# Placement of the tensor engine's wait for the eigenvector mix matrices in the second graph layer

A Trainium2 kernel in raw Bass, reviewed for correctness before it was run.

## The reference

~~~python
import numpy as np
import jax
import jax.numpy as jnp
def _softmax(x, axis=-1):
    return jax.nn.softmax(x, axis=axis)
def _gelu(x):
    return jax.nn.gelu(x, approximate=True)
def _silu(x):
    return jax.nn.silu(x)
def _sigmoid(x):
    return jax.nn.sigmoid(x)
def _layernorm(x, axis=-1, eps=1e-05):
    m = jnp.mean(x, axis=axis, keepdims=True)
    v = jnp.var(x, axis=axis, keepdims=True)
    return (x - m) / jnp.sqrt(v + eps)
def _scatter_add(tgt, idx, src, axis=0):
    return tgt.at[idx].add(src)
def _segment_sum(src, seg, n):
    return jax.ops.segment_sum(src, seg, n)
kernel_name = 'mk_adj_ffn_d2_adj_r2_ccca41'
def setup_inputs(seed: int=0):
    np.random.seed(seed)
    _w = jnp.asarray
    def _rec_inputs():
        import jax
        import jax.numpy as jnp
        _gk = jax.random.key(seed)
        x = -0.000125 + 0.9999 * jax.random.normal(jax.random.fold_in(_gk, 1), (128, 64, 128), jnp.float32)
        _a = jax.random.bernoulli(jax.random.fold_in(_gk, 2), 0.125, (64, 64))
        _a = jnp.logical_or(_a, jnp.swapaxes(_a, -1, -2))
        _a = jnp.logical_or(_a, jnp.eye(64, dtype=bool))
        _af = _a.astype(jnp.float32)
        _af = _af * jax.random.uniform(jax.random.fold_in(_gk, 3), (64, 64), jnp.float32, 0.05, 0.000488281)
        adj = _af
        return (x, adj)
    x, adj = _rec_inputs()
    def _L0_gnn_setup():
        import jax, jax.numpy as jnp
        import numpy as np
        B, T, D, H = (64, 1024, 128, 128)
        MAX_SKIP = 4
        def _lstm_last(Wih, Whh, bih, bhh, xs):
            N, _, Hd = xs.shape
            bias = bih + bhh
            def step(carry, x_t):
                h, c = carry
                g = x_t @ Wih.T + h @ Whh.T + bias
                i, f, gg, o = jnp.split(g, 4, axis=-1)
                c = jax.nn.sigmoid(f) * c + jax.nn.sigmoid(i) * jnp.tanh(gg)
                h = jax.nn.sigmoid(o) * jnp.tanh(c)
                return ((h, c), None)
            init = (jnp.zeros((N, Hd), xs.dtype), jnp.zeros((N, Hd), xs.dtype))
            (h_last, _), _ = jax.lax.scan(step, init, jnp.swapaxes(xs, 0, 1))
            return h_last
        key = jax.random.key(seed)
        ks = jax.random.split(key, 8)
        s = 0.05
        x = jax.random.normal(ks[0], (B, T, D), jnp.float32)
        adj = jax.random.uniform(ks[1], (T, T), jnp.float32) / T
        Wg0 = jax.random.normal(ks[2], (D, H), jnp.float32) * s
        bg0 = jnp.zeros((H,), jnp.float32)
        Wg1 = jax.random.normal(ks[3], (H, H), jnp.float32) * s
        bg1 = jnp.zeros((H,), jnp.float32)
        Wih = jax.random.normal(ks[4], (MAX_SKIP, 4 * H, H), jnp.float32) * s
        Whh = jax.random.normal(ks[5], (MAX_SKIP, 4 * H, H), jnp.float32) * s
        bih = jax.random.normal(ks[6], (MAX_SKIP, 4 * H), jnp.float32) * s
        bhh = jax.random.normal(ks[7], (MAX_SKIP, 4 * H), jnp.float32) * s
        return dict(x=x, adj=adj, Wg0=Wg0, bg0=bg0, Wg1=Wg1, bg1=bg1, Wih=Wih, Whh=Whh, bih=bih, bhh=bhh)
    _L0_gnn_all = _L0_gnn_setup()
    _L0_gnn_in = {k: v for k, v in _L0_gnn_all.items() if k in ('Wg0', 'bg0', 'Wg1', 'bg1', 'Wih', 'Whh', 'bih', 'bhh')}
    del _L0_gnn_all
    def _L0_ffn_setup():
        import jax, jax.numpy as jnp
        import numpy as np
        B, K, D = (256, 16, 128)
        E = 32
        H = int(D * 0.25)
        key = jax.random.key(seed)
        ks = jax.random.split(key, 7)
        d_rs = D ** (-0.5)
        h_rs = H ** (-0.5)
        x = jax.random.normal(ks[0], (B, K, D), dtype=jnp.float32)
        router_w = jax.random.uniform(ks[1], (E, D), jnp.float32, -d_rs, d_rs)
        router_b = jax.random.uniform(ks[2], (E,), jnp.float32, -d_rs, d_rs)
        W1 = jax.random.uniform(ks[3], (E, D, H), jnp.float32, -h_rs, h_rs)
        b1 = jax.random.uniform(ks[4], (E, H), jnp.float32, -h_rs, h_rs)
        W2 = jax.random.uniform(ks[5], (E, H, D), jnp.float32, -d_rs, d_rs)
        b2 = jax.random.uniform(ks[6], (E, D), jnp.float32, -d_rs, d_rs)
        return {'x': x, 'router_w': router_w, 'router_b': router_b, 'W1': W1, 'b1': b1, 'W2': W2, 'b2': b2}
    _L0_ffn_all = _L0_ffn_setup()
    _L0_ffn_in = {k: v for k, v in _L0_ffn_all.items() if k in ('router_w', 'router_b', 'W1', 'b1', 'W2', 'b2')}
    del _L0_ffn_all
    def _L1_gnn_setup():
        import jax, jax.numpy as jnp
        import numpy as np
        B, N, D_IN, HID, D_OUT = (64, 512, 128, 128, 128)
        key = jax.random.key(seed)
        kf, ka, kw1, kw2 = jax.random.split(key, 4)
        features = jax.random.normal(kf, (B, N, D_IN), dtype=jnp.float32)
        A = jax.random.uniform(ka, (N, N), dtype=jnp.float32)
        A = 0.5 * (A + A.T)
        lim1 = float(np.sqrt(6.0 / (D_IN + HID)))
        lim2 = float(np.sqrt(6.0 / (HID + D_OUT)))
        W1 = jax.random.uniform(kw1, (D_IN, HID), minval=-lim1, maxval=lim1, dtype=jnp.float32)
        b1 = jnp.zeros((HID,), jnp.float32)
        W2 = jax.random.uniform(kw2, (HID, D_OUT), minval=-lim2, maxval=lim2, dtype=jnp.float32)
        b2 = jnp.zeros((D_OUT,), jnp.float32)
        return {'features': features, 'A': A, 'W1': W1, 'b1': b1, 'W2': W2, 'b2': b2}
    _L1_gnn_all = _L1_gnn_setup()
    _L1_gnn_in = {k: v for k, v in _L1_gnn_all.items() if k in ('W1', 'b1', 'W2', 'b2')}
    del _L1_gnn_all
    def _L1_ffn_setup():
        import jax, jax.numpy as jnp
        import numpy as np
        TOP_K = 2
        key = jax.random.key(seed)
        ks = jax.random.split(key, 4)
        B, L, D, H, E = (8, 2048, 128, 512, 8)
        s = 0.02
        return {'x': jax.random.normal(ks[0], (B, L, D), jnp.float32), 'Wg': jax.random.normal(ks[1], (D, E), jnp.float32) * s, 'bg': jnp.zeros((E,), jnp.float32), 'W1': jax.random.normal(ks[2], (E, D, H), jnp.float32) * s, 'b1': jnp.zeros((E, H), jnp.float32), 'W2': jax.random.normal(ks[3], (E, H, D), jnp.float32) * s, 'b2': jnp.zeros((E, D), jnp.float32)}
    _L1_ffn_all = _L1_ffn_setup()
    _L1_ffn_in = {k: v for k, v in _L1_ffn_all.items() if k in ('Wg', 'bg', 'W1', 'b1', 'W2', 'b2')}
    del _L1_ffn_all
    return {'x': x, 'adj': adj, 'L0_gnn_Wg0': _L0_gnn_in['Wg0'], 'L0_gnn_bg0': _L0_gnn_in['bg0'], 'L0_gnn_Wg1': _L0_gnn_in['Wg1'], 'L0_gnn_bg1': _L0_gnn_in['bg1'], 'L0_gnn_Wih': _L0_gnn_in['Wih'], 'L0_gnn_Whh': _L0_gnn_in['Whh'], 'L0_gnn_bih': _L0_gnn_in['bih'], 'L0_gnn_bhh': _L0_gnn_in['bhh'], 'L0_ffn_router_w': _L0_ffn_in['router_w'], 'L0_ffn_router_b': _L0_ffn_in['router_b'], 'L0_ffn_W1': _L0_ffn_in['W1'], 'L0_ffn_b1': _L0_ffn_in['b1'], 'L0_ffn_W2': _L0_ffn_in['W2'], 'L0_ffn_b2': _L0_ffn_in['b2'], 'L1_gnn_W1': _L1_gnn_in['W1'], 'L1_gnn_b1': _L1_gnn_in['b1'], 'L1_gnn_W2': _L1_gnn_in['W2'], 'L1_gnn_b2': _L1_gnn_in['b2'], 'L1_ffn_Wg': _L1_ffn_in['Wg'], 'L1_ffn_bg': _L1_ffn_in['bg'], 'L1_ffn_W1': _L1_ffn_in['W1'], 'L1_ffn_b1': _L1_ffn_in['b1'], 'L1_ffn_W2': _L1_ffn_in['W2'], 'L1_ffn_b2': _L1_ffn_in['b2']}
def reference(x, adj, L0_gnn_Wg0, L0_gnn_bg0, L0_gnn_Wg1, L0_gnn_bg1, L0_gnn_Wih, L0_gnn_Whh, L0_gnn_bih, L0_gnn_bhh, L0_ffn_router_w, L0_ffn_router_b, L0_ffn_W1, L0_ffn_b1, L0_ffn_W2, L0_ffn_b2, L1_gnn_W1, L1_gnn_b1, L1_gnn_W2, L1_gnn_b2, L1_ffn_Wg, L1_ffn_bg, L1_ffn_W1, L1_ffn_b1, L1_ffn_W2, L1_ffn_b2):
    import jax
    import jax.numpy as jnp
    def _L0_gnn_ref(x, adj, Wg0, bg0, Wg1, bg1, Wih, Whh, bih, bhh):
        import jax, jax.numpy as jnp
        import numpy as np
        B, T, D, H = (64, 1024, 128, 128)
        MAX_SKIP = 4
        def _lstm_last(Wih, Whh, bih, bhh, xs):
            N, _, Hd = xs.shape
            bias = bih + bhh
            def step(carry, x_t):
                h, c = carry
                g = x_t @ Wih.T + h @ Whh.T + bias
                i, f, gg, o = jnp.split(g, 4, axis=-1)
                c = jax.nn.sigmoid(f) * c + jax.nn.sigmoid(i) * jnp.tanh(gg)
                h = jax.nn.sigmoid(o) * jnp.tanh(c)
                return ((h, c), None)
            init = (jnp.zeros((N, Hd), xs.dtype), jnp.zeros((N, Hd), xs.dtype))
            (h_last, _), _ = jax.lax.scan(step, init, jnp.swapaxes(xs, 0, 1))
            return h_last
        h = jax.nn.relu(jnp.einsum('ts,bsh->bth', adj, x @ Wg0 + bg0))
        h = jax.nn.relu(jnp.einsum('ts,bsh->bth', adj, h @ Wg1 + bg1))
        Bv, Tv, Hd = h.shape
        for p in range(1, MAX_SKIP + 1):
            nw = Tv // p
            wins = h[:, :nw * p, :].reshape(Bv * nw, p, Hd)
            last = _lstm_last(Wih[p - 1], Whh[p - 1], bih[p - 1], bhh[p - 1], wins)
            idx = jnp.arange(nw) * p + (p - 1)
            h = h.at[:, idx, :].set(last.reshape(Bv, nw, Hd))
        return h
    def _L0_ffn_ref(x, router_w, router_b, W1, b1, W2, b2):
        import jax, jax.numpy as jnp
        import numpy as np
        B, K, D = (256, 16, 128)
        E = 32
        H = int(D * 0.25)
        xf = x.reshape(-1, D)
        logits = xf @ router_w.T + router_b
        idx = jnp.argmax(logits, axis=-1)
        w1t = jnp.take(W1, idx, axis=0)
        h = jnp.einsum('nd,ndh->nh', xf, w1t) + jnp.take(b1, idx, axis=0)
        h = jax.nn.relu(h)
        w2t = jnp.take(W2, idx, axis=0)
        out = jnp.einsum('nh,nhd->nd', h, w2t) + jnp.take(b2, idx, axis=0)
        out = jax.nn.relu(out)
        return out.reshape(x.shape)
    def _L1_gnn_ref(features, A, W1, b1, W2, b2):
        import jax, jax.numpy as jnp
        import numpy as np
        B, N, D_IN, HID, D_OUT = (64, 512, 128, 128, 128)
        deg = jnp.sum(A, axis=0) + jnp.sum(A, axis=1) - jnp.diagonal(A)
        d_inv_sqrt = jnp.where(deg > 0, jax.lax.rsqrt(deg), 0.0)
        L = jnp.diag(deg) - A
        L_norm = d_inv_sqrt[:, None] * L * d_inv_sqrt[None, :]
        _, U = jnp.linalg.eigh(L_norm)
        agg = jnp.einsum('mn,bnd->bmd', U.T, features)
        h = jax.nn.relu(agg @ W1 + b1)
        out = h @ W2 + b2
        return jnp.einsum('nm,bmd->bnd', U, out)
    def _L1_ffn_ref(x, Wg, bg, W1, b1, W2, b2):
        import jax, jax.numpy as jnp
        import numpy as np
        TOP_K = 2
        B, L, D = x.shape
        E = W1.shape[0]
        xf = x.reshape(-1, D)
        gate_logits = xf @ Wg + bg
        top_w, top_i = jax.lax.top_k(gate_logits, TOP_K)
        top_w = jax.nn.softmax(top_w, axis=-1)
        w_dense = jnp.sum(jax.nn.one_hot(top_i, E, dtype=xf.dtype) * top_w[..., None], axis=1)
        out = jnp.zeros_like(xf)
        for e in range(E):
            h = jax.nn.gelu(xf @ W1[e] + b1[e], approximate=False)
            out = out + w_dense[:, e:e + 1] * (h @ W2[e] + b2[e])
        return out.reshape(B, L, D)
    x = x + _L0_gnn_ref(_layernorm(x, axis=-1), adj, L0_gnn_Wg0, L0_gnn_bg0, L0_gnn_Wg1, L0_gnn_bg1, L0_gnn_Wih, L0_gnn_Whh, L0_gnn_bih, L0_gnn_bhh)
    x = x + _L0_ffn_ref(_layernorm(x, axis=-1), L0_ffn_router_w, L0_ffn_router_b, L0_ffn_W1, L0_ffn_b1, L0_ffn_W2, L0_ffn_b2)
    x = x + _L1_gnn_ref(_layernorm(x, axis=-1), adj, L1_gnn_W1, L1_gnn_b1, L1_gnn_W2, L1_gnn_b2)
    x = x + _L1_ffn_ref(_layernorm(x, axis=-1), L1_ffn_Wg, L1_ffn_bg, L1_ffn_W1, L1_ffn_b1, L1_ffn_W2, L1_ffn_b2)
    return x
_drawn_inputs = setup_inputs
def setup_inputs(seed=0):
    import zlib
    import numpy as np
    out = dict(_drawn_inputs(seed))
    spreads = {'L0_gnn_bg0': (0.0, 0.8),
     'L0_gnn_bg1': (0.0, 0.748),
     'L1_gnn_b1': (0.0, 0.1),
     'L1_gnn_b2': (0.0, 0.1),
     'L1_ffn_bg': (0.0, 0.1),
     'L1_ffn_b1': (0.0, 0.568),
     'L1_ffn_b2': (0.0, 0.1)}
    factors = {'L0_gnn_Wg0': 8.0,
     'L0_gnn_Wg1': 7.66,
     'L0_gnn_Wih': 3.815,
     'L0_gnn_Whh': 4.927,
     'L0_ffn_b1': 3.698}
    for name, (base, spread) in spreads.items():
        noise = np.random.default_rng([zlib.crc32(name.encode()), seed]).standard_normal(out[name].shape)
        drawn = base * np.exp(spread * noise) if base else spread * noise
        out[name] = jnp.asarray(drawn.astype(out[name].dtype))
    for name, factor in factors.items():
        out[name] = (out[name] * factor).astype(out[name].dtype)
    return out
~~~

## The kernel before

This version passed the check below.

Parts that the change does not touch are left out, as marked.

~~~python
from contextlib import ExitStack
import concourse.bass as bass
from concourse import mybir
F32 = mybir.dt.float32
BF16 = mybir.dt.bfloat16
F32R = mybir.dt.float32r
I32 = mybir.dt.int32
ALU = mybir.AluOpType
ACT = mybir.ActivationFunctionType
AX = mybir.AxisListType
P = 128
D = 128
NODES = 64
BATCH = 128
TOK = BATCH * NODES
TILE = 512
NT = TOK // TILE
RING = 4
LAG = 3
GROUP = 4
SKIPS = 4
AFTER = 3
# ... lines 23 to 26 left out
EPS = 1e-5
SHIFTS = 24
PASSES = 6
PASSES_LSTM = 4
LEAF = 16
SWEEPS_LSTM, SWEEPS_FFN = 6, 5
BIG = 2.0 ** 100
# ... lines 34 to 47 left out
def build(nc, xT, adj, adjT, wg, bg0, bg1, wihT, whhT, bih, bhh, rwT, rb, f0w1, f0b1, f0w2, f0b2,
          g1w, g1b1, g1b2, wgate, bgate, f1w1, f1b1, f1w2, f1b2, outT):
    with ExitStack() as ctx:
        def sb(name, shape, dt=F32):
            return ctx.enter_context(nc.sbuf_tensor(name, shape, dt))
        def sem(name):
            return ctx.enter_context(nc.semaphore(name))
        X = sb("X", [P, TOK])
        with ExitStack() as first:
            Hh, WL, W11, W21, W10, W20 = (first.enter_context(nc.sbuf_tensor(name, shape, F32)) for name, shape in (
# ... lines 58 to 63 left out
        NXH, NXL = sb("NXH", [P, GROUP, TILE], F32R), sb("NXL", [P, GROUP, TILE], F32R)
        HIDH, HIDL = sb("HIDH", [P, RING, TILE], F32R), sb("HIDL", [P, RING, TILE], F32R)
        W21L = sb("W21L", [P, E1, C1, D], F32R)
        WG = sb("WG", [P, 2, D])
        BG = sb("BG", [P, 2, D])
        WIH, WHH = WL[:, 0], WL[:, 1]
        BL = sb("BL", [P, 2, SKIPS, 4])
        RW = sb("RW", [P, E0])
        RB = sb("RB", [P, E0])
# ... lines 73 to 77 left out
        WGATE = sb("WGATE", [P, E1])
        BGATE = sb("BGATE", [P, E1])
# ... lines 80 to 93 left out
        MIX_A = sb("MIX_A", [P, P])
        MIX_U = sb("MIX_U", [P, P])
        MIX_UT = sb("MIX_UT", [P, P])
        CX = sb("CX", [P, GROUP, TILE])
        SQ = sb("SQ", [P, GROUP, TILE])
        RS = sb("RS", [P, GROUP, TILE])
        NX = sb("NX", [P, GROUP, TILE])
        PS = ctx.enter_context(nc.psum_tensor("PS", [P, 8, TILE], F32))
        LG = sb("LG", [P, GROUP * 4, E0])
# ... lines 103 to 105 left out
        RSTD = sb("RSTD", [P, GROUP * 4])
        OHT = RS[0:E0, :, :]
# ... lines 108 to 112 left out
        WB, PR = SQ[:, 0:2, :], SQ[:, 2:4, :]
        BLS = sb("BLS", [P, SKIPS, 4])
        GT = (CX, SQ)
        CC, TC, HS = RS[:, 0:2, :], RS[:, 2:4, :], NX[:, 0:2, :]
# ... lines 117 to 119 left out
        ADJ = sb("ADJ", [NODES, NODES])
        ADJT = sb("ADJT", [NODES, NODES])
        mix_zero = sem("mix_zero")
        WLOADS = [
# ... lines 124 to 130 left out
        GLOADS = [(WG[:, :, :], wg), (BG[:, 0, :], bg0.partition_broadcast(P)), (BG[:, 1, :], bg1.partition_broadcast(P))]
        N_LOADS = len(WLOADS)
        G_LOADS = len(GLOADS) + 2
        AQ = sb("AQ", [NODES, 2 * NODES])
        COL = sb("COL", [NODES, 2])
        RHS = sb("RHS", [NODES, NODES + 1])
        ROWS = sb("ROWS", [NODES, NODES + 1])
        sc = sb("sc", [NODES, 24])
        VC = sb("VC", [NODES, 4])
        ROWT = sb("ROWT", [NODES, 3, NODES])
        NE2 = sb("NE2", [NODES, 2, NODES])
        TMP = sb("TMP", [NODES, 2, NODES])
        SCRATCH = sb("SCRATCH", [NODES, 15 * 3 * NODES])
        XB = SCRATCH[:, 0:NODES * SHIFTS].rearrange("p (i k) -> p i k", k=SHIFTS)
        LAM = sb("LAM", [NODES, SHIFTS])
        REC = sb("REC", [NODES, SHIFTS])
        ZZ = sb("ZZ", [NODES, 2, NODES])
        V6 = sb("V6", [NODES, 3, 2])
        AE = sb("AE", [NODES, 3])
        SC3 = sb("SC3", [NODES, 3, 3])
        lf = sb("lf", [NODES, 42, LEAF + 1])
        UU = sb("UU", [NODES, 2, NODES])
# ... lines 153 to 156 left out
        leaf_v, sturm_v = sem("leaf_v"), sem("sturm_v")
        mixes_ready, rows_read = sem("mixes_ready"), sem("rows_read")
        S = {}
        LN = "mean cent sq var sd rec spread norm "
# ... lines 161 to 166 left out
        L = {(p, n): sem(f"lstm{p}_{n}") for p in range(1, SKIPS + 1) for n in ("gate", "act", "fc", "ig", "c", "tc", "h")}
# ... lines 168 to 182 left out
        GATES = (0, 2, 1, 3)
# ... lines 184 to 189 left out
        def _(sp):
# ... lines 191 to 201 left out
            for dst, src in WLOADS:
                sp.dma_start(dst, src).then_inc(ld_w, 16)
            sp.wait_ge(mixes_ready, 1)
            for m, (mix, u) in enumerate(((MIX_U, 0), (MIX_UT, 1))):
                for r in range(2):
                    blk = slice(r * NODES, (r + 1) * NODES)
                    sp.dma_start(mix[blk, blk], UU[:, u, :]).then_inc(mixes_ready, 16)
            with sp.Fori(0, NT) as t:
                sp.wait_ge(S["f1", "out"], t + 1)
# ... lines 211 to 295 left out
        def _(dve):
# ... lines 297 to 402 left out
            DR, ER, EP = ROWT[:, 0, :], ROWT[:, 1, :], ROWT[:, 2, :]
# ... lines 404 to 618 left out
            CUTS = slice(LEAF - 1, 3 * LEAF, LEAF)
            BELOW = slice(LEAF, 3 * LEAF + 1, LEAF)
# ... lines 621 to 623 left out
            GM, EQ, CD, CU, ZD, ZU = (three(k) for k in range(9, 15))
# ... lines 625 to 712 left out
            ch(v.tensor_copy(UU[:, :, :], PS[0:NODES, 1, 0:2 * NODES].rearrange("p (a b) -> p a b", a=2)))
            v.nop().then_inc(mixes_ready, 1)
            dve.wait_ge(S["f0", "out"], 1)
            with dve.Fori(0, NT // GROUP) as g:
# ... lines 717 to 740 left out
            GATE = (
# ... lines 742 to 756 left out
            DEVIATION = (
# ... lines 758 to 766 left out
            WEIGHTS = (
# ... lines 768 to 815 left out
            CHUNKS = GROUP * E1 * C1
# ... lines 817 to 844 left out
        def _(act):
# ... lines 846 to 860 left out
                for t in tiles_at(n - 1, 7):
                    act.wait_ge(S["g0", "m2"], t + 1)
                    a(Hh[:, tok(t)], PS[:, 7, :], ACT.Relu).then_inc(S["g0", "out"], 1)
            def at(st, n, g, u=0, per=1):
                act.wait_ge(S[st, n], g * (GROUP * per) + u + 1)
            def squares(st, g):
                for u in range(GROUP):
                    at(st, "cent", g, u)
                    a(SQ[:, u, :], CX[:, u, :], ACT.Square).then_inc(S[st, "sq"], 1)
            def deviations(st, g):
                at(st, "var", g, GROUP - 1)
                a(RSTD[:, :], PS[:, 4, 0:GROUP * 4], ACT.Sqrt, bias=eps_c[:, 0:1]).then_inc(S[st, "sd"], 1)
            act.wait_ge(bl_sum, 1)
            for p in range(1, SKIPS + 1):
                windows, batches, pairs = plan(p)
                cols = windows * batches
                with act.Fori(0, pairs) as i:
                    for t in range(p):
                        for u in range(2):
                            n = i * (2 * p) + (2 * t + u)
                            if t:
                                act.wait_ge(L[p, "h"], n - 1)
                            for m, k in enumerate(GATES):
                                if k == 1 and t == 0:
                                    continue
                                per = i * (2 * (4 * p - 1)) + ((0 if t == 0 else 6 + 8 * (t - 1)) + u * (3 if t == 0 else 4))
                                act.wait_ge(L[p, "gate"], per + (m + 1 if t or m < 2 else m))
                                last = a(GT[u][:, k, 0:cols], PS[:, 4 * u + k, 0:cols], ACT.Tanh if k == 2 else ACT.Sigmoid,
                                         bias=BLS[:, p - 1, k:k + 1])
                            last.then_inc(L[p, "act"], 1)
                        for u in range(2):
                            n = i * (2 * p) + (2 * t + u)
                            act.wait_ge(L[p, "c"], n + 1)
                            a(TC[:, u, 0:cols], CC[:, u, 0:cols], ACT.Tanh).then_inc(L[p, "tc"], 1)
                    act.wait_ge(L[p, "h"], i * (2 * p) + 2 * p)
            with act.Fori(0, NT // GROUP) as g:
                squares("f0", g)
                deviations("f0", g)
                for u in range(GROUP):
                    at("f0", "ohT", g, u)
                    a(NOT0[:, tok(g * GROUP + u)], PS[0:E0, 4 + u, :], ACT.Copy, scale=-1.0, bias=1.0)\
                        .then_inc(S["f0", "nots"], 1)
            nc.scalar.nop().then_inc(S["f0", "bank"], GROUP)
            act.wait_ge(S["f0", "nots"], NT)
            with act.Fori(0, NT // GROUP) as g:
                for u in range(GROUP):
                    a(OHT[:, u, :], NOT0[:, tok(g * GROUP + u)], ACT.Copy, scale=-1.0, bias=1.0)\
                        .then_inc(S["f0", "flags"], 1)
                for k in range(GROUP * C0 + AFTER):
                    if k < GROUP * C0:
                        at("f0", "hid", g, k, C0)
                        if k >= 4:
                            at("f0", "o", g, k - 4, C0)
                        a(CX[:, k % 4, :], PS[:, k % 4, :], ACT.Relu, bias=B10[:, k % C0:k % C0 + 1])\
                            .then_inc(S["f0", "act"], 1)
                    if k >= C0 + AFTER - 1 and (k - AFTER + 1) % C0 == 0:
                        u = (k - AFTER + 1) // C0 - 1
                        at("f0", "fin", g, u)
                        at("f0", "room", g, u)
                        a(SQ[:, u, :], PS[:, 4 + u, :], ACT.Relu).then_inc(S["f0", "relu"], 1)
                        at("f0", "relu", g, u)
                        nc.scalar.nop().then_inc(S["f0", "bank"], 1)
            with act.Fori(0, NT // GROUP) as g:
                squares("g1", g)
                deviations("g1", g)
                for u in range(GROUP):
                    at("g1", "m1", g, u)
                    a(RS[:, u, :], PS[:, 4 + u, :], ACT.Relu, bias=G1B1[:, 0:1]).then_inc(S["g1", "g"], 1)
            CHUNKS = GROUP * E1 * C1
            def prepare(k, n, banks=(3, 3, 3, 3)):
                for u in range(GROUP):
                    if k == 11 * u + 2:
                        at("f1", "cent", n, u)
                        a(RS[:, u, :], CX[:, u, :], ACT.Square).then_inc(S["f1", "sq"], 1)
                    if k == 11 * u + 6:
                        at("f1", "var", n, u)
                        a(RSTD[:, 4 * u:4 * u + 4], PS[:, banks[u], 0:4], ACT.Copy).then_inc(S["f1", "vars"], 1)
                    if k == (98, 102, 106, 128)[u]:
                        at("f1", "norm", n, u)
                        a(NXH[:, u, :], CX[:, u, :], ACT.Copy).then_inc(S["f1", "nxh"], 1)
                if k == 84:
                    act.wait_ge(S["f1", "gap"], n + 1)
                    a(M16[:, 4, :], M16[:, 2, :], ACT.Tanh, scale=0.5).then_inc(S["f1", "sig"], 1)
            def main(g, n):
                for k in range(CHUNKS + 1):
                    if k < CHUNKS:
                        ke, e, c = k // C1, (k // C1) % E1, k % C1
                        if c == 0:
                            at("f1", "wb", g, ke, E1)
                            at("f1", "prod", g, ke, E1)
                            a(WB[:, e % 2, :], PS[:, 4 + e % 2, :], ACT.Copy).then_inc(S["f1", "wbs"], 1)
                        at("f1", "hid", g, k, E1 * C1)
                        if k >= RING:
                            at("f1", "used", g, k - RING, E1 * C1)
                        a(HIDH[:, k % RING, :], PS[:, k % 3, :], ACT.Gelu, bias=B11[:, e, c:c + 1])
                        a(NX[:, k % RING, :], PS[:, k % 3, :], ACT.Gelu, bias=B11[:, e, c:c + 1]).then_inc(S["f1", "act"], 1)
                    if n is not None:
                        prepare(k, n)
            act.wait_ge(S["f1", "split"], 4)
            for k in range(CHUNKS + 1):
                prepare(k, 0, (3, 4, 5, 6))
            with act.Fori(0, NT // GROUP - 1) as g:
                main(g, g + 1)
            main(NT // GROUP - 1, None)
        @block.tensor
        def _(pe):
            mm = nc.tensor.matmul
            A, QT, I64 = AQ[:, 0:NODES], AQ[:, NODES:], ident[0:NODES, 0:NODES]
            sq = [NODES, NODES]
            requests = [0]
            def asked():
                requests[0] += 1
                pe.wait_ge(eig_req, requests[0])
            def variance(out, squares):
                for q in range(TILE // P):
                    last = mm(out[:, q:q + 1], squares[:, q * P:(q + 1) * P], mean_w[:, 0:1], start=True, stop=True)
                return last
            def spread(out, u):
                for q in range(TILE // P):
                    b = 4 * u + q
                    last = mm(out[:, q * P:(q + 1) * P], RSTD[:, b:b + 1].broadcast_to([P, P]), ident[:, :],
                              start=True, stop=True)
                return last
            def used(n, t):
                if t:
                    pe.wait_ge(S["g0", n], t)
            def made(n, t):
                pe.wait_ge(S["g0", n], t + 1)
            def by_blocks(bank, src, weight, t, n):
                for q in range(TILE // P):
                    last = mm(PS[:, bank, q * P:(q + 1) * P], src[:, t % 4, q * P:(q + 1) * P], weight, start=True, stop=True)
                last.then_inc(S["g0", n], 1)
            def gnn_after_column(step):
                for t in tiles_at(step, 0):
                    used("sd", t)
                    mm(PS[:, 2, :], mean_w[:, :], X[:, tok(t)], start=True, stop=True).then_inc(S["g0", "mean"], 1)
                for t in tiles_at(step, 3):
                    made("rec", t)
                    used("norm", t)
                    spread(PS[:, 3, :], t % 4).then_inc(S["g0", "spread"], 1)
                for t in tiles_at(step, 5):
                    made("y1s", t)
                    used("g", t)
                    by_blocks(5, SQ, MIX_A[:, :], t, "m1")
            def gnn_after_reflector(step):
                for t in tiles_at(step, 1):
                    made("sq", t)
                    variance(PS[:, 2, 0:4], SQ[:, t % 4, :]).then_inc(S["g0", "var"], 1)
                for t in tiles_at(step, 3):
                    made("norm", t)
                    used("y1s", t)
                    by_blocks(4, NX, WG[:, 0, :], t, "y1")
                for t in tiles_at(step, 5):
                    made("g", t)
                    used("y2s", t)
                    by_blocks(6, RS, WG[:, 1, :], t, "y2")
                for t in tiles_at(step, 6):
                    made("y2s", t)
                    used("out", t)
                    by_blocks(7, SQ, MIX_A[:, :], t, "m2")
            asked()
            mm(PS[0:NODES, 0, 0:NODES], ones[0:NODES, 0:NODES], TMP[:, 1, :], start=True, stop=True).then_inc(eig_pe, 1)
            for i in range(NODES - 2):
                asked()
                mm(PS[0:NODES, 0, 0:NODES + 1], COL[:, 0:1].broadcast_to(sq), RHS[:, :], start=True, stop=True)\
                    .then_inc(eig_pe, 1)
                if i == 0:
                    pe.wait_ge(ld_x, 64)
                    pe.wait_ge(ld_g, 16 * G_LOADS)
                gnn_after_column(i)
                asked()
                mm(PS[0:NODES, 1, 0:2 * NODES], VC[:, 0:1].broadcast_to(sq), AQ[:, :], start=True, stop=True)
                mm(PS[0:NODES, 1, 2 * NODES:2 * NODES + 1], A, VC[:, 0:1], start=True, stop=True).then_inc(eig_pe, 1)
                gnn_after_reflector(i)
            asked()
            mm(PS[0:NODES, 0, 0:3 * NODES], ones[0:NODES, 0:NODES], ROWT[:, :, :], start=True, stop=True)\
                .then_inc(eig_pe, 1)
            def at(st, n, g, u=0, per=1):
                pe.wait_ge(S[st, n], g * (GROUP * per) + u + 1)
            def moments(st, g):
                for u in range(GROUP):
                    mm(PS[:, u, :], mean_w[:, :], X[:, tok(g * GROUP + u)], start=True, stop=True)\
                        .then_inc(S[st, "mean"], 1)
                for u in range(GROUP):
                    at(st, "sq", g, u)
                    variance(PS[:, 4, 4 * u:4 * u + 4], SQ[:, u, :]).then_inc(S[st, "var"], 1)
                pe.wait_ge(S[st, "rec"], g + 1)
                for u in range(GROUP):
                    spread(PS[:, 4 + u, :], u).then_inc(S[st, "spread"], 1)
            def by_tokens(st, g, src, ready, weight, bank, made):
                for u in range(GROUP):
                    at(st, ready, g, u)
                    for q in range(TILE // P):
                        last = mm(PS[:, bank + u, q * P:(q + 1) * P], src[:, u, q * P:(q + 1) * P], weight,
                                  start=True, stop=True)
                    last.then_inc(S[st, made], 1)
            def gnn(st, weights, mixes):
                with pe.Fori(0, NT // GROUP) as g:
                    moments(st, g)
                    by_tokens(st, g, NX, "norm", weights[:, 0, :], 0, "y1")
                    by_tokens(st, g, SQ, "y1s", mixes[0][:, :], 4, "m1")
                    by_tokens(st, g, RS, "g", weights[:, 1, :], 0, "y2")
                    by_tokens(st, g, SQ, "y2s", mixes[1][:, :], 4, "m2")
                    at(st, "out", g, GROUP - 1)
            pe.wait_ge(rows_read, 1)
            pe.wait_ge(S["g0", "out"], NT)
            pe.wait_ge(ld_w, 16 * N_LOADS)
            for p in range(1, SKIPS + 1):
                windows, batches, pairs = plan(p)
                if p > 1:
                    pe.wait_ge(L[p - 1, "h"], 2 * (p - 1) * plan(p - 1)[2])
                with pe.Fori(0, pairs) as i:
                    for t in range(p):
                        for u in range(2):
                            n = i * (2 * p) + (2 * t + u)
                            gates = [k for k in GATES if t or k != 1]
                            if t:
                                pe.wait_ge(L[p, "act"], n - 1)
                            for k in gates:
                                ins = mm(wide(PS[:, 4 * u + k, :], p), WIH[:, p - 1, k, :], window(p, i * 2 + u, t),
                                         start=True, stop=(t == 0))
                                if t == 0:
                                    ins.then_inc(L[p, "gate"], 1)
                            if t:
                                pe.wait_ge(L[p, "h"], n - 1)
                                for k in gates:
                                    mm(wide(PS[:, 4 * u + k, :], p), WHH[:, p - 1, k, :], wide(HS[:, u, :], p),
                                       start=False, stop=True).then_inc(L[p, "gate"], 1)
                    pe.wait_ge(L[p, "act"], i * (2 * p) + 2 * p)
            pe.wait_ge(L[SKIPS, "h"], 2 * SKIPS * plan(SKIPS)[2])
            with pe.Fori(0, NT // GROUP) as g:
                pe.wait_ge(S["f0", "res"], g * GROUP + GROUP)
                moments("f0", g)
                for u in range(GROUP):
                    at("f0", "norm", g, u)
                    for q in range(TILE // P):
                        last = mm(PS[:, u, q * E0:(q + 1) * E0], NX[:, u, q * P:(q + 1) * P], RW[:, :],
                                  start=True, stop=True)
                    last.then_inc(S["f0", "lg"], 1)
                pe.wait_ge(S["f0", "oh"], g + 1)
                for u in range(GROUP):
                    for q in range(TILE // P):
                        last = mm(PS[0:E0, 4 + u, q * P:(q + 1) * P], ONE0[:, 4 * u + q, :], ident[:, :],
                                  start=True, stop=True)
                    last.then_inc(S["f0", "ohT"], 1)
                pe.wait_ge(S["f0", "nots"], g * GROUP + GROUP)
            pe.wait_ge(S["f0", "kept"], NT)
            def experts(g):
                LAG = 2
                for k in range(GROUP * C0 + LAG):
                    if k < GROUP * C0:
                        u, c = k // C0, k % C0
                        if k >= 4:
                            at("f0", "act", g, k - 4, C0)
                        mm(PS[:, k % 4, :], W10[:, c, :], Hh[:, tok(g * GROUP + u)], start=True, stop=False)
                        mm(PS[:, k % 4, :], neg_sel[:, c, :], NOT0[:, tok(g * GROUP + u)], start=False, stop=True)\
                            .then_inc(S["f0", "hid"], 1)
                    if k >= LAG:
                        j = k - LAG
                        u, c = j // C0, j % C0
                        if c == 0:
                            at("f0", "bank", g, u)
                        at("f0", "act", g, j, C0)
                        mm(PS[:, 4 + u, :], W20[:, c, :], CX[:, j % 4, :], start=(c == 0), stop=False)\
                            .then_inc(S["f0", "o"], 1)
                        if c == C0 - 1:
                            at("f0", "flags", g, u)
                            mm(PS[:, 4 + u, :], B20[:, :], OHT[:, u, :], start=False, stop=True)\
                                .then_inc(S["f0", "fin"], 1)
            with pe.Fori(0, NT // GROUP - 1) as g:
                experts(g)
            asked()
            mm(PS[0:NODES, 0, 0:NODES], VC[:, 0:1].broadcast_to(sq), I64, start=True, stop=True).then_inc(eig_pe, 1)
            pe.wait_ge(rows_read, 2)
            experts(NT // GROUP - 1)
            pe.wait_ge(S["f0", "bank"], GROUP + NT)
            asked()
            mm(PS[0:NODES, 0, 0:NODES], ZZ[:, 0, :], I64, start=True, stop=True).then_inc(eig_pe, 1)
            asked()
            mm(PS[0:NODES, 1, 0:NODES], QT, ZZ[:, 1, :], start=True, stop=True)
            mm(PS[0:NODES, 1, NODES:2 * NODES], ZZ[:, 1, :], QT, start=True, stop=True).then_inc(eig_pe, 1)
            pe.wait_ge(S["f0", "out"], 1)
            pe.wait_ge(mixes_ready, 1 + 4 * 16)
            gnn("g1", G1W, (MIX_U, MIX_UT))
            CHUNKS = GROUP * E1 * C1
            def product(out, wh, wl, xh, xl, start, stop):
                mm(out, wh, xh, start=start, stop=False)
                mm(out, wl, xh, start=False, stop=False)
                return mm(out, wh, xl, start=False, stop=stop)
            def prepare(k, n, banks=(3, 3, 3, 3)):
                for u in range(GROUP):
                    if k == 11 * u:
                        if u and banks[u] == banks[u - 1]:
                            at("f1", "vars", n, u - 1)
                        mm(PS[:, banks[u], :], mean_w[:, :], X[:, tok(n * GROUP + u)], start=True, stop=True)\
                            .then_inc(S["f1", "mean"], 1)
                    if k == 11 * u + 7:
                        at("f1", "sq", n, u)
                        variance(PS[:, banks[u], 0:4], RS[:, u, :]).then_inc(S["f1", "var"], 1)
                    if k == 53 + 5 * u:
                        if u == 0:
                            pe.wait_ge(S["f1", "rec"], n + 1)
                        elif banks[u] == banks[u - 1]:
                            at("f1", "norm", n, u - 1)
                        spread(PS[:, banks[u], :], u).then_inc(S["f1", "spread"], 1)
                if k == 72:
                    at("f1", "norm", n, GROUP - 1)
                    for b in range(GROUP * 4):
                        last = mm(PS[:, 3, b * E1:(b + 1) * E1], CX[:, b // 4, (b % 4) * P:(b % 4 + 1) * P], WGATE[:, :],
                                  start=True, stop=True)
                    last.then_inc(S["f1", "lg"], 1)
                if k == CHUNKS - C1:
                    pe.wait_ge(S["f1", "w3"], n + 1)
                    for q in range(TILE // P):
                        last = mm(PS[:, 3, q * P:(q + 1) * P], GW3[:, q, :, :].rearrange("p u k -> p (u k)"), ident_b[:, :],
                                  start=True, stop=True)
                    last.then_inc(S["f1", "wT"], 1)
            def main(g, n):
                for k in range(CHUNKS + LAG):
                    if k < CHUNKS:
                        ke, u, e, c = k // C1, k // C1 // E1, (k // C1) % E1, k % C1
                        if k == 0:
                            pe.wait_ge(S["f1", "wTs"], g + 1)
                        if c == 0:
                            if ke >= 2:
                                at("f1", "wbs", g, ke - 2, E1)
                            mm(PS[:, 4 + e % 2, :], sel1[:, u, e, :], WT3[:, :], start=True, stop=True)\
                                .then_inc(S["f1", "wb"], 1)
                        if k % (E1 * C1) == 0:
                            at("f1", "nxl", g, u)
                        if k >= 3:
                            at("f1", "act", g, k - 3, E1 * C1)
                        cols = slice(c * P, (c + 1) * P)
                        product(PS[:, k % 3, :], W11H[:, e, cols], W11L[:, e, cols], NXH[:, u, :], NXL[:, u, :],
                                True, True).then_inc(S["f1", "hid"], 1)
                    if k >= LAG:
                        j = k - LAG
                        ke, e, c = j // C1, (j // C1) % E1, j % C1
                        if c == 0:
                            at("f1", "prod", g, ke, E1)
                        at("f1", "low", g, j, E1 * C1)
                        last = product(PS[:, 6 + e % 2, :], W21H[:, e, c, :], W21L[:, e, c, :],
                                       HIDH[:, j % RING, :], HIDL[:, j % RING, :], c == 0, c == C1 - 1)
                        last.then_inc(S["f1", "used"], 1)
                    if n is not None:
                        prepare(k, n)
            pe.wait_ge(S["f1", "split"], 4)
            for k in range(CHUNKS):
                prepare(k, 0, (3, 4, 5, 6))
            with pe.Fori(0, NT // GROUP - 1) as g:
                main(g, g + 1)
            main(NT // GROUP - 1, None)
def kernel(x, adj, L0_gnn_Wg0, L0_gnn_bg0, L0_gnn_Wg1, L0_gnn_bg1, L0_gnn_Wih, L0_gnn_Whh, L0_gnn_bih, L0_gnn_bhh,
           L0_ffn_router_w, L0_ffn_router_b, L0_ffn_W1, L0_ffn_b1, L0_ffn_W2, L0_ffn_b2, L1_gnn_W1, L1_gnn_b1,
           L1_gnn_W2, L1_gnn_b2, L1_ffn_Wg, L1_ffn_bg, L1_ffn_W1, L1_ffn_b1, L1_ffn_W2, L1_ffn_b2):
    import numpy as np
    import concourse.bacc as bacc
    from concourse.bass_utils import run_bass_kernel_spmd
    def n(a):
        return np.asarray(a)
    def lstm_w(w):
        return n(w).transpose(2, 0, 1).reshape(D, SKIPS, 4, D)
    def lstm_b(b):
        return n(b).reshape(SKIPS, 4, D).transpose(2, 0, 1)
    arrays = dict(
        xT=n(x).reshape(TOK, D).T, adj=n(adj), adjT=n(adj).T,
        wg=np.stack([n(L0_gnn_Wg0), n(L0_gnn_Wg1)], axis=1), bg0=n(L0_gnn_bg0), bg1=n(L0_gnn_bg1),
        wihT=lstm_w(L0_gnn_Wih), whhT=lstm_w(L0_gnn_Whh), bih=lstm_b(L0_gnn_bih), bhh=lstm_b(L0_gnn_bhh),
        rwT=n(L0_ffn_router_w).T, rb=n(L0_ffn_router_b),
        f0w1=n(L0_ffn_W1).transpose(1, 0, 2).reshape(D, C0, P),
        f0b1=n(L0_ffn_b1).reshape(C0, P).T,
        f0w2=n(L0_ffn_W2).reshape(C0, P, D).transpose(1, 0, 2), f0b2=n(L0_ffn_b2),
        g1w=np.stack([n(L1_gnn_W1), n(L1_gnn_W2)], axis=1), g1b1=n(L1_gnn_b1).reshape(D, 1), g1b2=n(L1_gnn_b2),
        wgate=n(L1_ffn_Wg), bgate=n(L1_ffn_bg),
        f1w1=n(L1_ffn_W1).transpose(1, 0, 2), f1b1=n(L1_ffn_b1).reshape(E1, C1, P).transpose(2, 0, 1),
        f1w2=n(L1_ffn_W2).reshape(E1, C1, P, D).transpose(2, 0, 1, 3), f1b2=n(L1_ffn_b2).T,
    )
    arrays = {k: np.ascontiguousarray(a) for k, a in arrays.items()}
    nc = bacc.Bacc("TRN2", target_bir_lowering=False, num_devices=1)
    args = [nc.dram_tensor(k, a.shape, mybir.dt.from_np(a.dtype), kind="ExternalInput").ap()
            for k, a in arrays.items()]
    args.append(nc.dram_tensor("outT", (D, TOK), F32, kind="ExternalOutput").ap())
    build(nc, *args)
    r = run_bass_kernel_spmd(nc, [arrays], core_ids=[0])
    return np.ascontiguousarray(r.results[0]["outT"].T).reshape(BATCH, NODES, D)
~~~

## The change

The second graph layer mixes nodes with MIX_U and MIX_UT, which are filled by DMA from the eigenvectors that the vector engine copies out of PSUM. The change moves the tensor engine's wait for those DMAs from before the layer to just before the first product that reads a mix matrix. The layernorm moments and the first weight product of the first group no longer wait for the four DMAs, so their latency is hidden behind useful matmuls. The wait stands inside the group loop with a constant value, so later trips pass it at once.

~~~diff
--- before.py
+++ after.py
@@ -1057,8 +1057,9 @@
             def gnn(st, weights, mixes):
                 with pe.Fori(0, NT // GROUP) as g:
                     moments(st, g)
                     by_tokens(st, g, NX, "norm", weights[:, 0, :], 0, "y1")
+                    pe.wait_ge(mixes_ready, 1 + 4 * 16)
                     by_tokens(st, g, SQ, "y1s", mixes[0][:, :], 4, "m1")
                     by_tokens(st, g, RS, "g", weights[:, 1, :], 0, "y2")
                     by_tokens(st, g, SQ, "y2s", mixes[1][:, :], 4, "m2")
                     at(st, "out", g, GROUP - 1)
@@ -1139,9 +1140,8 @@
             asked()
             mm(PS[0:NODES, 1, 0:NODES], QT, ZZ[:, 1, :], start=True, stop=True)
             mm(PS[0:NODES, 1, NODES:2 * NODES], ZZ[:, 1, :], QT, start=True, stop=True).then_inc(eig_pe, 1)
             pe.wait_ge(S["f0", "out"], 1)
-            pe.wait_ge(mixes_ready, 1 + 4 * 16)
             gnn("g1", G1W, (MIX_U, MIX_UT))
             CHUNKS = GROUP * E1 * C1
             def product(out, wh, wl, xh, xl, start, stop):
                 mm(out, wh, xh, start=start, stop=False)
~~~

## The check

The check is the build for the chip, then a run in the instruction-level simulator with its race detector on. The run must end, and the outputs must be finite and agree with the reference within bounds. The ways it can end:

A. it passes
B. a data race: two accesses to the same memory (SBUF, PSUM or DRAM) that nothing orders, a PSUM bank conflict among them
C. a semaphore race: a wait that different increments can meet, or an increment or clear that is not ordered with a wait and can change what the wait sees
D. deadlock or hang: instructions wait on each other for ever, whether the build finds the cycle, the simulator stops, or the run times out
E. NaN or inf turns up in an output or on the way
F. wrong values: finite, but they differ from the reference by more than the check allows
G. a read of memory that was never written or still holds another tile's data, or an access out of bounds
H. the build refuses the kernel: no space, an operand or instruction that the hardware rules do not allow, or a check of the builder such as low-precision accumulation
I. the chip stops the program with an error

## The review, before the run

**Readers of MIX_U and MIX_UT.** `mixes_ready` receives 1 from `v.nop().then_inc(mixes_ready, 1)` and 16 from each of four DMAs, 65 in all. `pe.wait_ge(mixes_ready, 1 + 4 * 16)` therefore asks for the full total. It stands before the "m1" product, and "m2" follows in program order. The data edge to both matrices is intact. The loop makes NT // GROUP = 4 trips; the semaphore stays at 65, so trips 1 to 3 pass immediately.

**Deadlock.** The PE reaches the new wait after waiting for "norm". The vector engine starts its g1 loop only after the `mixes_ready` nop, and SP needs only `sp.wait_ge(mixes_ready, 1)` before its DMAs. No cycle is visible.

**What else the old wait ordered.** The last eigen step writes PSUM bank 1: `mm(PS[0:NODES, 1, 0:NODES], QT, ZZ[:, 1, :], ...)` and its transpose into columns 64 to 127. The vector engine reads them with `ch(v.tensor_copy(UU[:, :, :], PS[0:NODES, 1, 0:2 * NODES]...))`, and only then raises `mixes_ready`. The old wait thus also told the PE that bank 1 had been read.

**The PE after the change.** After `.then_inc(eig_pe, 1)` the only wait left is `pe.wait_ge(S["f0", "out"], 1)`. Then `moments("g1", 0)` issues four mean matmuls without a wait: `mm(PS[:, u, :], mean_w[:, :], X[...])`. At u = 1 this overwrites all 128 partitions and 512 columns of bank 1, including the 64 × 128 block that the copy reads.

**Can "f0 out" order the two?** The vector engine itself executes `dve.wait_ge(S["f0", "out"], 1)` directly after the copy and the nop. An increment of its own meeting that wait would have to precede the copy. The ACT code shown never increments it. It reports the finished f0 residual, most likely from the pool engine, whose code is left out, and has no reason to follow the UU copy. The last `asked()` comes before the eigenvector matmuls, so it does not help. The "sq", "rec" and "norm" waits all come after the four mean writes.

**Timing.** The u = 0 mean matmul streams 512 fp32 columns into bank 0 first, while the copy is about 128 elements per partition. The copy will often finish first, so the values may come out right. That is luck, not order. The race detector needs an edge and finds none between the PE write and the vector read. If the copy were late, UU would hold means, or the two engines would meet in one bank and quadrant, which the Trainium skill's PSUM page describes as a collision error.

**Other banks in the first trip.**
- Bank 0: its eigen result was read before the vector engine could form `ZZ[:, 1, :]` and make the last request. Safe.
- Banks 2 and 3: their ACT readers are closed by `at("f0", "act", g, j, C0)` over all chunks. Safe.
- Banks 4 to 7: closed by `pe.wait_ge(S["f0", "bank"], GROUP + NT)`, 4 + 16 = 20. Safe.
- "y1" writes banks 0 to 3 only after "norm", which follows the UU copy in vector order. Safe.
- Later trips start after `at(st, "out", g, GROUP - 1)`. Safe.

**X, shapes, numerics.** X is complete at "f0 out". No operand, shape, dtype or start flag changes. There is no new uninitialised read, and nothing for the build to refuse.

**Least trust.** The first-trip mean matmul at u = 1 into `PS[:, 1, :]` against the copy into UU. A wait for `mixes_ready` ≥ 1 before `moments` would restore the order and still hide the DMAs.

Chances: A 6%, B 87%, C 2%, D 1%, E 0.5%, F 2%, G 1%, H 0.3%, I 0.2%.

Forecast: B.

## The result

The version failed with a data race.

~~~text
PsumBankConflict: PSUM bank conflict (core 0): PE WRITE(PS) and the earlier DVE READ(PS) both use PSUM bank 1, partitions 0-31, and nothing orders them: the earlier instruction is DVE instruction #6078 and engine PE is only synchronized with DVE instructions through #6077. Two engines may not access one 2048-byte PSUM bank within the same 32-partition quadrant at the same time, reads included and whether or not their bytes overlap (here partitions 0-63 on DVE and 0-127 on PE): the bank is one single-ported RAM per partition and the hardware does not arbitrate. On trn2 the NEFF runs to completion and NRT reports TRAINIUM_NC_ERROR_TYPE_PSUM_COLLISION (NRT_EXEC_COMPLETED_WITH_ERR, code 1004), a colliding read can return corrupted data and a colliding Activation or DVE write is mostly dropped; measured for every pairing of a PE write, an Activation read or write and a DVE read or write in one block, clean across quadrants and across banks. Order the two with a semaphore wait, or put them on different banks. (neuron-cc's scheduler fences such pairs, in a pass concourse does not run; Tile serializes the accesses to each PSUM bank.)
Prior Instruction I-5973 : DVE TensorCopy wait:S[eig_pe]>=129 out=[dt.float32@UU_set:[[128, 64], [1, 128]]] in=[dt.float32@PS_set+512:[[4096, 64], [1, 128]]]  update:S[eig_v]++1
Current Instruction I-11970 :  PE Matmult out=[dt.float32@PS_set+512:[[4096, 128], [1, 512]]] in=[dt.float32@X_set:R[PE_tmp_11968][[8192, 128], [1, 512]], dt.float32@mean_w_set:[[128, 128], [1, 128]]] start_tensor_calc=True stop_tensor_calc=True tile_size=(128, 128) tile_position=(0, 0)  update:S[g1_mean]++1
~~~

## The repair

A later version passed the same check. Against the failing version:

~~~diff
--- before.py
+++ after.py
@@ -1135,18 +1135,19 @@
             pe.wait_ge(rows_read, 2)
             experts(NT // GROUP - 1)
             pe.wait_ge(S["f0", "bank"], GROUP + NT)
             asked()
             mm(PS[0:NODES, 0, 0:NODES], ZZ[:, 0, :], I64, start=True, stop=True).then_inc(eig_pe, 1)
             asked()
             mm(PS[0:NODES, 1, 0:NODES], QT, ZZ[:, 1, :], start=True, stop=True)
             mm(PS[0:NODES, 1, NODES:2 * NODES], ZZ[:, 1, :], QT, start=True, stop=True).then_inc(eig_pe, 1)
             pe.wait_ge(S["f0", "out"], 1)
+            pe.wait_ge(mixes_ready, 1)
             gnn("g1", G1W, (MIX_U, MIX_UT))
             CHUNKS = GROUP * E1 * C1
             def product(out, wh, wl, xh, xl, start, stop):
                 mm(out, wh, xh, start=start, stop=False)
                 mm(out, wl, xh, start=False, stop=False)
                 return mm(out, wh, xl, start=False, stop=stop)
             def prepare(k, n, banks=(3, 3, 3, 3)):
                 for u in range(GROUP):
                     if k == 11 * u:
~~~

## Why

**The fault.** The old `pe.wait_ge(mixes_ready, 1 + 4 * 16)` guarded two things. It held back the reads of `MIX_U` and `MIX_UT`, and it also told the PE that the vector engine had finished reading PSUM bank 1. The change moved it behind `moments(st, g)` and the "y1" product, which is late enough for the first job and too late for the second.

**Order of events.**
1. The last eigenvector products write bank 1, columns 0 to 127, on partitions 0 to 63.
2. `ch(v.tensor_copy(UU[:, :, :], PS[0:NODES, 1, 0:2 * NODES]...))` reads that block. The message shows this copy waiting on `eig_pe` >= 129. The PE code counts to the same number: 1 + 62 × 2 + 1 + 1 + 1 + 1 = 129, so the wait is for the last eigenvector product.
3. The PE, having issued that product, meets only `pe.wait_ge(S["f0", "out"], 1)` before it enters `gnn`.
4. `moments` issues its mean products without any wait. The one for u = 1 writes `PS[:, 1, :]`: 128 partitions, 512 columns. This is the message's PE write at `PS_set+512` with the update `g1_mean`.

The PE's knowledge of the vector engine ends one instruction short: synchronized "through #6077", where the copy is #6078. The copy signals `eig_v`, and the PE code as printed never waits on that semaphore. `S["f0", "out"]` evidently gives no edge from the copy. The code that raises it is left out, but the message settles that it does not help.

The trip must be the first. Before any later trip the PE has passed the moved wait at 65, and 65 includes the vector engine's own increment after the copy.

The message names the bank rule, which ignores whether bytes overlap. Here they do overlap: the copy's 64 × 128 block lies inside the matmul's output. With nothing to order them, the write could also overwrite data not yet read.

**The repair.** The single added line is `pe.wait_ge(mixes_ready, 1)` before `gnn`. In the printed code the first increment can only come from `v.nop().then_inc(mixes_ready, 1)`, which follows the copy on the vector engine. The four DMAs cannot supply it, because SP issues them only after its own `sp.wait_ge(mixes_ready, 1)`. So the wait has one possible source, and no mean product of this layer can be issued until it is met. That orders the two accesses, provided the nop is itself held until the copy completes; it does not merely quiet the detector.

The wait for 65 inside the loop stays where the change put it. It has nothing to do with this fault: it still orders the DMA writes of the mix matrices before "m1" and "m2". The repaired version therefore still lets the DMAs overlap the moments and "y1", and gives up only the overlap with the copy.

**Not settled.** The `ch` and `v` helpers are left out, so how the nop is held behind the copy's completion cannot be read here. The Trainium skill's PSUM page warns that an increment on a trailing nop alone is not a completion signal. The simulator accepted the order in the earlier and in the repaired version. Whether the copy and the write really overlap in time, and whether values would have been wrong, is not run. The gain in time from the move is not shown either.

## On a chip

Yes, if the two accesses overlap in time: the Trainium skill's PSUM page records that a matmul write and a VectorE read in one bank and quadrant raise a collision error with status 1004 and that colliding reads mostly return wrong data. By the code, a copy that ran after the mean product would put means into `UU`, and from there into both mix matrices and the whole second graph layer. How often the timing would line up is not shown.

## The review in hindsight

The review named the fault, the bank, the product and the letter. The deciding step was to ask "What else the old wait ordered" and to find that it also covered the vector engine's read of bank 1, not only the DMAs. It then listed what the PE still waits for and found only `S["f0", "out"]`.

It ruled out soundly that an increment of the vector engine's own on that semaphore gives the edge: the vector engine itself waits on it directly after the copy. Its guess that the pool engine raises it remains a guess, but the message bears out that no edge comes that way.

Its suggested cure, a wait for `mixes_ready` >= 1 before `moments`, is the repair.

At least one statement has no support in what is shown: "The copy will often finish first". No start times were given for either engine. The forecast did not rest on it.

## What to carry to other kernels

When a wait is moved later, list every buffer and PSUM bank that the instructions now ahead of it read or write, and find for each what orders the last access by another engine. A wait named for one hand-over may also be the only edge that says another engine has finished reading a bank. If the full count comes too late, an early wait for a smaller count can restore the lost edge, provided only the reader's own increment can satisfy it and that increment marks the completion of the read. On PSUM the check between two engines goes by bank and 32-partition quadrant, not by bytes.
